# A change to a kernel

A Trainium2 kernel in raw Bass. Each change is traced through the code before it is run; then its result is given, and at the end why.

## The inputs

The reference program's inputs, by name, type and shape:

~~~text
x: float32 [4096, 64]
adj: float32 [4096, 4096]
L0_gnn_W: float32 [64, 64]
L0_gnn_b: float32 [64]
L1_gnn_W: float32 [64, 64]
L1_gnn_b: float32 [64]
L1_gnn_scale: float32 []
L1_gnn_Wq: float32 [64, 64]
L1_gnn_bq: float32 [64]
L1_gnn_scale_q: float32 []
L1_gnn_Wk: float32 [64, 64]
L1_gnn_bk: float32 [64]
L1_gnn_scale_k: float32 []
L1_gnn_att_bias: float32 []
L1_gnn_att_scale: float32 []
L2_gnn_weight: float32 [64, 64]
L2_gnn_bias: float32 [64]
L3_gnn_weight: float32 [64, 64]
L3_gnn_bias: float32 [64]
~~~

## The kernel

This version passes the check below. Parts that the changes do not touch are left out, as marked.

~~~python
import concourse.bass as bass
from concourse import mybir
from contextlib import ExitStack
# ... lines 4 to 9 stand in the diff
AX = mybir.AxisListType
N = 4096
D = 64
P = 128
T = N // P
BANK = 512
EPS = 1e-5
UNIT = 2 * BANK
HALF = N // 2
RING = 4
# ... lines 20 to 25 stand in the diff
MIN_NORM = 1e-15
BALL_FLOOR = 1e-6
KAPPA = 2.0 ** 39
ROWS = D + 3
QUART = N // 4
ROT = 3
RING2 = 6
# ... lines 33 to 41 stand in the diff
            return ctx.enter_context(nc.sbuf_tensor(name, shape, dt))
        named = {}
        def sem(name):
            if name not in named:
                named[name] = ctx.enter_context(nc.semaphore(name))
            return named[name]
        ring = sb("ring", [P, RING, HALF])
        ring2 = ring[:, :, :].rearrange("p r (u n) -> p (r u) n", u=2)
        X = sb("X", [P, T, D])
        H = sb("H", [P, T, D])
        Y = sb("Y", [P, T, ROWS])
        TA = sb("TA", [P, N])
        TB = sb("TB", [P, N])
        work = sb("work", [P, 12 * SLOT])
        PS = ctx.enter_context(nc.psum_tensor("PS", [P, 8 * BANK], F32))
        def slot(k, n=1):
            return work[:, k * SLOT:(k + n) * SLOT]
# ... lines 59 to 62 left out
        wbd = {k: sb(f"wbd_{k}", [P, P]) for k in ("l0", "l1", "q", "k", "w2", "w3")}
        BIASES = ("l0", "l1", "q", "k", "w2", "w3")
# ... lines 65 to 78 left out
        ystage = sb("ystage", [P, 4, D + 1])
        zstage = sb("zstage", [P, ROT, P])
        sstage = sb("sstage", [P, 4, 3 * D], BF16)
        kmask = sb("kmask", [P, 1])
        tri_above = sb("tri_above", [P, P], BF16)
        tri_rest = sb("tri_rest", [P, P], BF16)
        tm = {k: sb(f"time_{k}", [P, T]) for k in ("h", "q", "k")}
        cen = nodes(slot(10))
        sqr = nodes(slot(11))
        def grp(ap, g):
            return ap[:, g * TG:(g + 1) * TG]
        def over_c(v, g):
            return grp(v, g).unsqueeze(2).broadcast_to([P, TG, D])
        def banks(a, b):
            return PS[:, a * BANK:b * BANK]
        def z_of(first, g):
            return banks(first + 2 * g, first + 2 * g + 2).rearrange("p (t c) -> p t c", t=TG)
        q_hh, q_ll, k_hl = (slot(k).bitcast(F16) for k in range(3))
        HL = nodes(slot(5))
        HBq, HBk = nodes(slot(6)), nodes(slot(7))
        Q2 = slot(8).bitcast(F16).rearrange("p (t s c) -> p t s c", t=T, s=2)
        K2 = slot(9).bitcast(F16).rearrange("p (t s c) -> p t s c", t=T, s=2)
        att = slot(6).rearrange("p (k n) -> p k n", k=2)
        prob = slot(7, 2).rearrange("p (k n) -> p k n", k=4)
        def trio(first):
            return work[:, first * UNIT:(first + ROT) * UNIT].rearrange("p (k n) -> p k n", k=ROT)
        sqz, rin, sum_, rad, wgt = (trio(ROT * k) for k in range(5))
        kap_l = work[:, 15 * UNIT:17 * UNIT].bitcast(BF16)
# ... lines 107 to 116 stand in the diff
            if isinstance(j, tuple):
                it, k = j
                n0 = Q * T + k - back
# ... lines 120 to 122 left out
        def walk2(eng, step):
            for Q in range(4):
                for j in range(RING2):
                    step(Q, j)
                with eng.Fori(1, T // RING2) as it:
# ... lines 128 to 136 left out
        def prior(u, rot):
            return None if isinstance(u[1], int) and count(u) <= rot else count(u) - rot
        def loads2(u):
            return u[3] * 16 + 16
        def agg2_col(t):
            g, t = t // TG, t % TG
            return (2 + 3 * g + t // 7) * BANK + (t % 7) * (D + 1)
        def ring0(k):
            return ring[:, k, :] if k < RING else slot(k - RING)
        def u1(u):
# ... lines 147 to 166 stand in the diff
                    sp.dma_start(scal[:, :], scalars.partition_broadcast(P)).then_inc(sem("biases_loaded"), 16)
            for wname, wsrc in (("l0", w0_t), ("l1", w1_t), ("q", wq_t), ("k", wk_t), ("w2", w2), ("w3", w3)):
# ... lines 169 to 179 stand in the diff
                load(k, tile(k))
            with sp.Fori(1, 2 * T // RING) as it:
                for k in range(RING):
                    sp.wait_ge(sem("prob_ready"), (it * RING + (k - RING + 1)) * 2)
                    load(k, tile((it, k)))
            sp.wait_ge(sem("prob_ready"), 4 * T)
            def load2(Q, j):
                u = unit(Q, j, 0)
                if u is None:
                    return
                if prior(u, RING2) is not None:
                    sp.wait_ge(sem("rad_ready"), prior(u, RING2))
                sp.dma_start(ring2[:, u[2], :], adj_tiles[u[1], :, Q * QUART:(Q + 1) * QUART])\
# ... lines 193 to 210 stand in the diff
                sp.dma_start(grp(out_nodes, g), grp(X, g)).then_inc(sem("stored"), 16)
            sp.wait_ge(sem("stored"), 16 * G)
        @block.gpsimd
        def _(pool):
            chain = [0]
            def link(ins):
                chain[0] += 1
                ins.then_inc(sem("pool_chain"), 1)
                pool.wait_ge(sem("pool_chain"), chain[0])
# ... lines 220 to 224 left out
            link(nc.gpsimd.memset(ident[:, :], 0.0))
            link(nc.gpsimd.affine_select(out=ident[:, :], in_=ident[:, :], compare_op=ALU.not_equal, fill=1.0,
                                         base=0, pattern=[[-1, P]], channel_multiplier=1))
            nc.gpsimd.tensor_copy(identh[:, :], ident[:, :]).then_inc(sem("consts_ready"), 1)
            link(nc.gpsimd.memset(kmask[:, :], 0.0))
            link(nc.gpsimd.affine_select(out=kmask[:, :], in_=kmask[:, :], compare_op=ALU.not_equal, fill=KAPPA,
                                         base=-(D + 1), pattern=[[0, 1]], channel_multiplier=1))
# ... lines 232 to 265 stand in the diff
            def step2(Q, j):
                for u in ([unit(0, 0, 0)] if (Q, j) == (0, 0) else []) + [unit(Q, j, -1)]:
                    if u is None:
                        continue
                    if prior(u, ROT) is not None:
                        pool.wait_ge(sem("z_ready"), prior(u, ROT))
                    nc.gpsimd.tensor_copy(zstage[0:ROWS, u[2] % ROT, :], TA[0:ROWS, bass.ts(u[1], P)])\
                      .then_inc(sem("zstaged"), 1)
                u = unit(Q, j, 2)
                if u:
# ... lines 276 to 278 left out
                    if prior(u, ROT) is not None:
# ... lines 280 to 282 left out
                    if prior(u, ROT) is not None:
                        pool.wait_ge(sem("agg2_done"), prior(u, ROT))
                    nc.gpsimd.tensor_copy(ystage[:, k, :], Y[:, u[1], 0:D + 1]).then_inc(sem("ystaged"), 1)
            walk2(pool, step2)
            for g in range(G):
                pool.wait_ge(sem("ln_centred"), 4 * G)
                pool.wait_ge(sem("biases_loaded"), 16 * 7)
                nc.gpsimd.tensor_tensor(grp(X, g), grp(X, g), bias[:, 5:6, :].broadcast_to([P, TG, D]), ALU.add)\
                  .then_inc(sem("bias3_added"), 1)
            pool.wait_ge(sem("parts3_ready"), G)
# ... lines 293 to 306 stand in the diff
            def clear(first, last, signal=None):
                for b in range(first, last):
                    ins = mm(PS[:, b * BANK:(b + 1) * BANK], zeros[:, 0:P], zeros[:, :], start=True, stop=True)
                return ins
            def add(out_ap, lhsT, rhs):
                return mm(out_ap, lhsT, rhs, start=False, stop=True, skip_group_check=True)
            def to_nodes(rhs, g, dst, b=None):
                for a in (2 * g, 2 * g + 1):
                    if b is not None:
                        bias_rows(b, dst + a)
                    for q in range(4):
                        o = banks(dst + a, dst + a + 1).rearrange("p (r b c) -> p b r c", r=2, b=4)
                        ins = mm(o[:, q, :, :], TA[:, a * BANK + q * P:a * BANK + (q + 1) * P], rhs,
                                 start=b is None, stop=True, skip_group_check=True)
                return ins
            def bias_rows(b, bank):
                return mm(banks(bank, bank + 1).rearrange("p (t c) -> p t c", c=D), bones[0:96, :],
                          brow[0:96, b:b + 1, :].broadcast_to([96, BANK // D, D]), start=True, stop=True)
            def flip(src, g, dst):
                for u in range(g * TG // 2, (g + 1) * TG // 2):
                    ins = nc.tensor.transpose(PS[:, dst * BANK + u * P:dst * BANK + (u + 1) * P],
                                              src[:, 2 * u:2 * u + 2, :], ident[:, :])
                return ins
            def linear(w, b, g, dst):
                for a in (2 * g, 2 * g + 1):
                    if b is not None:
                        bias_rows(b, dst + a)
                    for u in range(4 * a, 4 * a + 4):
                        ins = mm(PS[:, dst * BANK + u * P:dst * BANK + (u + 1) * P], TA[:, u * P:(u + 1) * P], w,
                                 start=b is None, stop=True, skip_group_check=True)
                return ins
            def copied_out(name, n=1):
                pe.wait_ge(sem(f"{name}_a"), n)
# ... lines 340 to 358 stand in the diff
            to_nodes(wbd["l0"][:, :], 0, 4, 0).then_inc(sem("z0_ready"), 1)
            pe.wait_ge(sem("sums_out0_v"), 1)
            to_nodes(wbd["l0"][:, :], 1, 4, 0).then_inc(sem("z0_ready"), 1)
            pe.wait_ge(sem("deg_added"), 2 * T)
            for t in range(T):
                ins = mm(PS[:, t:t + 1], TB[:, t * P:(t + 1) * P], ones[:, :], start=True, stop=True)
            ins.then_inc(sem("deg_summed"), 1)
            pe.wait_ge(sem("deg_out"), 1)
            for g in range(G):
                pe.wait_ge(sem("feats_ready_l1"), g + 1)
                flip(H, g, 0).then_inc(sem("hT_ready"), 1)
                pe.wait_ge(sem("hT_out"), g + 1)
                linear(wbd["l1"][:, :], 1, g, 4).then_inc(sem("lin_h"), 1)
            for g in range(G):
                pe.wait_ge(sem("feats1_ready"), g + 1)
                flip(HL, g, 0).then_inc(sem("hlT_ready"), 1)
# ... lines 375 to 377 left out
            def fold(src, half, g, dst):
                o = banks(dst, dst + 2).bitcast(F16)
                for t in range(TG):
                    for r in range(2):
                        ins = nc.tensor.transpose(o[r * D:(r + 1) * D, t * P:(t + 1) * P], src[:, g * TG + t, half, :],
                                                  identh[:, :])
                return ins
            for g in range(G):
# ... lines 386 to 391 left out
                for t in range(TG):
                    ins = nc.tensor.transpose(o[:, t * P:(t + 1) * P], K2[:, g * TG + t, :, :], identh[:, :])
                ins.then_inc(sem("khl_ready"), 1)
# ... lines 395 to 399 left out
            def scores(k, u, n, first, jt):
# ... lines 401 to 403 left out
                for c in range(2):
# ... lines 405 to 407 left out
                    ins = mm(o, k_hl[:, bass.ts(jt, P)], q_ll[:, i0:i0 + BANK], start=False, stop=True)
                ins.then_inc(sem("scores_ready"), 1)
            def gather1(k, u, n):
                pe.wait_ge(sem("prob_ready"), n + 1)
                for c in range(2):
                    ins = add(PS[D * c:D * c + D, u * BANK:(u + 1) * BANK], ystage[:, k, 0:D],
                              prob[:, u, c * BANK:(c + 1) * BANK])
                ins.then_inc(sem("agg1_done"), 1)
            def turn1(it, peeled):
                for k in range(2):
                    jt = it * 2 + k
                    pe.wait_ge(sem("staged1"), it * 2 + (k + 1))
# ... lines 420 to 434 left out
            def flip_rows(src, g):
                for t in range(g * TG, (g + 1) * TG):
                    ins = nc.tensor.transpose(PS[0:ROWS, t * P:(t + 1) * P], src[:, t, :], ident[:, :])
# ... lines 438 to 450 left out
            def step2(Q, j):
                u = unit(Q, j, 0)
                if u:
# ... lines 454 to 457 left out
                    for c in range(2):
                        ins = mm(z_bank(k, c), zstage[0:ROWS, k, :], TB[0:ROWS, Q * QUART + c * BANK:Q * QUART + (c + 1) * BANK],
                                 start=True, stop=True)
                    ins.then_inc(sem("z_ready"), 1)
                u = unit(Q, j, 1)
                if u:
                    k = u[2] % ROT
                    pe.wait_ge(sem("sqz_ready"), count(u))
                    for c in range(2):
                        ins = add(z_bank(k, c), kap_l[0:ROWS, bass.ts(u[1], P)],
                                  kap_r[0:ROWS, u[0] * QUART + c * BANK:u[0] * QUART + (c + 1) * BANK])
                    ins.then_inc(sem("zk_ready"), 1)
                u = unit(Q, j, 4)
                if u:
# ... lines 472 to 474 left out
                    if isinstance(u[1], int) and u[1] == 0:
                        if u[0] > 0:
                            pe.wait_ge(sem("quarter_out"), u[0])
                        clear(0, 2)
                    for c in range(2):
                        ins = add(PS[0:D + 1, c * BANK:(c + 1) * BANK], ystage[:, k, :], wgt[:, k, c * BANK:(c + 1) * BANK])
                    ins.then_inc(sem("agg2_done"), 1)
            walk2(pe, step2)
            for g in range(G):
                pe.wait_ge(sem("quarter_out"), 2 * g + 2)
                for t in range(g * TG, (g + 1) * TG):
                    ins = mm(PS[:, agg2_col(t):agg2_col(t) + D + 1], TB[0:D + 1, t * P:(t + 1) * P], ident[0:D + 1, 0:D + 1],
                             start=True, stop=True)
                ins.then_inc(sem("agg2_nodes"), 1)
            for g in range(G):
# ... lines 490 to 494 left out
                linear(wbd["w2"][:, :], 4, g, 4).then_inc(sem("lin_w2"), 1)
            for g in range(G):
                pe.wait_ge(sem("feats_ready_l3"), g + 1)
                flip(H, g, 0).then_inc(sem("h3T_ready"), 1)
# ... lines 499 to 540 stand in the diff
            to_nodes(ident[:, :], 1, 0).then_inc(sem("agg3_nodes"), 1)
        @block.scalar
        def _(act):
            def one(name, out_ap, in_ap, func, wait, **kw):
                act.wait_ge(sem(wait[0]), wait[1])
                nc.scalar.activation(out_ap, in_ap, func, **kw).then_inc(sem(name), 1)
            def norm(L):
                for g in range(G):
                    one("ln_sq", grp(sqr, g), grp(cen, g), ACT.Square, ("ln_centred", L * G + g + 1))
                for g in range(G):
                    one("ln_sd", grp(st[2], g), grp(st[1], g), ACT.Sqrt, ("ln_var", L * G + g + 1))
            def flipped_out(name, g, ready):
# ... lines 553 to 558 stand in the diff
                flipped_out("hT_out", g, "hT_ready")
            def lorentz_squares(tag, first, g):
                act.wait_ge(sem(f"lin_{tag}"), g + 1)
                z = z_of(first, g)
# ... lines 563 to 566 left out
            def lorentz_root(tag, g):
                one(f"{tag}_root", grp(st[4], g), grp(st[3], g), ACT.Sqrt, (f"{tag}_ratio", g + 1))
# ... lines 569 to 580 left out
            for tag, src, dst in (("q", HBq, Q2), ("k", HBk, K2)):
                for g in range(G):
                    one(f"{tag}_high", grp(dst, g)[:, :, 0, :], grp(src, g), ACT.Copy, (f"{tag}_point", g + 1))
# ... lines 584 to 592 left out
            def sigm(u, n, first):
# ... lines 594 to 597 left out
                nc.scalar.activation(att[:, u % 2, :], PS[:, b * BANK:(b + 2) * BANK], ACT.Sigmoid,
                                     bias=att_sc[:, 2:3], scale=att_sc[:, 1:2]).then_inc(sem("att_ready"), 1)
# ... lines 600 to 615 left out
            def step2(Q, j):
# ... lines 617 to 639 left out
                if u:
                    k = u[2] % ROT
                    act.wait_ge(sem("lnr_ready"), count(u))
                    nc.scalar.activation(rin[:, k, :], rin[:, k, :], ACT.Exp, scale=-0.5).then_inc(sem("rin_ready"), 1)
                u = unit(Q, j, 5)
                if u and isinstance(u[1], int) and u[1] == T - 1:
                    act.wait_ge(sem("agg2_done"), count(u))
                    nc.scalar.activation(TB[0:D + 1, u[0] * QUART:(u[0] + 1) * QUART], PS[0:D + 1, 0:QUART], ACT.Copy)\
# ... lines 648 to 650 left out
            for g in range(G):
                for b in range(3):
                    n = min(7, TG - 7 * b)
                    t = g * TG + 7 * b
                    one("agg2_copied", Gn[:, t:t + n, :],
                        PS[:, agg2_col(t):agg2_col(t) + n * (D + 1)].rearrange("p (t c) -> p t c", t=n),
                        ACT.Copy, ("agg2_nodes", g + 1))
            for g in range(G):
                flipped_out("tanT_out", g, "tanT_ready")
            for g in range(G):
                one("v_sq", grp(sqr, g), z_of(4, g), ACT.Square, ("lin_w2", g + 1))
            for g in range(G):
                one("v_root", grp(st[2], g), grp(st[1], g), ACT.Sqrt, ("v_norm2", g + 1))
            for g in range(G):
                one("v_tanh", grp(st[4], g), grp(st[3], g), ACT.Tanh, ("v_norm", g + 1))
            norm(3)
            for g in range(G):
                flipped_out("h3T_out", g, "h3T_ready")
            for g in range(G):
# ... lines 670 to 690 stand in the diff
            chain = [0]
            def link(ins):
                chain[0] += 1
                ins.then_inc(sem("dve_chain"), 1)
                dve.wait_ge(sem("dve_chain"), chain[0])
            last = [0] * G
            def hold(g):
                dve.wait_ge(sem("dve_chain"), last[g])
            def chained(g, ins):
                chain[0] += 1
                last[g] = chain[0]
                ins.then_inc(sem("dve_chain"), 1)
            def rsqrt(name, v, root, before=0):
                for g in range(G):
                    dve.wait_ge(sem(name), before + g + 1)
# ... lines 706 to 712 left out
                for g in range(G):
                    hold(g)
                    chained(g, V.tensor_scalar(grp(st[9], g), grp(st[9], g), -0.5, 1.5, ALU.mult, ALU.add))
# ... lines 716 to 718 left out
            def norm(L, done, dst=H):
# ... lines 720 to 727 left out
                for g in range(G):
                    hold(g)
                    V.tensor_tensor(grp(cen, g), grp(X, g), over_c(st[0], g), ALU.add).then_inc(sem("ln_centred"), 1)
                if L == 1:
                    dve.wait_ge(sem("deg_summed"), 1)
                    V.tensor_scalar(deg[:, :], PS[:, 0:T], 1e-8, None, ALU.max).then_inc(sem("deg_out"), 1)
# ... lines 734 to 736 left out
                for g in range(G):
                    hold(g)
                    V.tensor_scalar(grp(st[1], g), grp(st[1], g), 1.0 / D, EPS, ALU.mult, ALU.add)\
# ... lines 740 to 744 left out
                     .then_inc(sem(done), 1)
            def copy_out(name, dst, src, ready):
                dve.wait_ge(sem(ready[0]), ready[1])
# ... lines 748 to 765 stand in the diff
            link(V.tensor_tensor(brem[:, :, :], bias[:, :, :], bcut[0][:, :, :], ALU.subtract))
            link(V.tensor_copy(bcut[1][:, :, :], brem[:, :, :]))
            link(V.tensor_tensor(bcut[2][:, :, :], brem[:, :, :], bcut[1][:, :, :], ALU.subtract))
            for k in range(3):
                V.tensor_copy(brow[32 * k:32 * k + 1, :, :], bcut[k][32 * k:32 * k + 1, :, :]).then_inc(sem("brow_ready"), 1)
            dve.wait_ge(sem("scales_ready"), 1)
# ... lines 772 to 777 stand in the diff
                chained(g, V.scalar_tensor_tensor(grp(X, g), z_of(4, g), 0.0, grp(X, g), ALU.max, ALU.add))
            norm(1, "feats_ready_l1")
            def lorentz_ratio(tag, scale, ssum, ssq):
# ... lines 781 to 783 left out
                for g in range(G):
                    dve.wait_ge(sem(f"{tag}_sig"), g + 1)
                    chained(g, V.tensor_scalar(grp(tm[tag], g), grp(tm[tag], g), scale, 1.1, ALU.mult, ALU.add))
# ... lines 787 to 794 left out
                for g in range(G):
                    hold(g)
                    V.scalar_tensor_tensor(grp(st[3], g), grp(ssq, g), -1.0, grp(ssum, g), ALU.add, ALU.mult)\
                     .then_inc(sem(f"{tag}_ratio"), 1)
            def lorentz_point(tag, first, dst, half, time_factor, done):
# ... lines 800 to 805 left out
                for g in range(G):
                    hold(g)
                    chained(g, V.tensor_tensor(grp(st[6], g), grp(st[6], g), grp(st[4], g), ALU.add))
                for g in range(G):
                    hold(g)
                    chained(g, V.scalar_tensor_tensor(grp(dst, g), z_of(first, g), half, over_c(st[6], g), ALU.mult, ALU.mult))
                for g in range(G):
                    hold(g)
                    if time_factor is None:
                        V.tensor_copy(grp(dst, g)[:, :, 0], grp(tm[tag], g)).then_inc(sem(done), 1)
                    else:
                        V.tensor_scalar(grp(dst, g)[:, :, 0], grp(tm[tag], g), *time_factor).then_inc(sem(done), 1)
# ... lines 818 to 823 stand in the diff
                for g in range(G):
                    dve.wait_ge(sem(f"{tag}_high"), g + 1)
                    V.tensor_tensor(grp(dst, g)[:, :, 1, :], grp(src, g), grp(dst, g)[:, :, 0, :], ALU.subtract)\
# ... lines 827 to 830 left out
            link(V.reciprocal(att_sc[:, 0:1], scal[:, 4:5]))
            link(V.tensor_scalar(att_sc[:, 0:1], att_sc[:, 0:1], 2.0, None, ALU.mult))
            link(V.tensor_scalar(att_sc[:, 1:2], att_sc[:, 0:1], top[:, 1:2], top[:, 2:3], ALU.mult, ALU.mult))
            V.tensor_scalar(att_sc[:, 2:3], att_sc[:, 0:1], scal[:, 3:4], None, ALU.add).then_inc(sem("att_scale_ready"), 1)
            for g in range(G):
                copy_out("qll_out", q_ll[:, g * HALF:(g + 1) * HALF], banks(4 + 2 * g, 6 + 2 * g).bitcast(F16),
                         ("qll_ready", g + 1))
            def product(u, n, s, loaded, first):
                dve.wait_ge(sem("att_ready"), n + 1)
                dve.wait_ge(sem(f"adj_loaded{s}"), loaded)
                if not first:
                    dve.wait_ge(sem("agg1_done"), n - 3)
                V.tensor_tensor(prob[:, u, :], att[:, u % 2, :], ring[:, s, (u % 2) * UNIT:(u % 2 + 1) * UNIT], ALU.mult)\
                 .then_inc(sem("prob_ready"), 1)
            def turn1(it, loaded, peeled):
                for k in range(2):
                    for u in range(4):
                        product(u, it * 8 + (4 * k + u), 2 * k + u // 2, loaded, peeled and k == 0)
# ... lines 849 to 887 left out
            for g in range(G):
                V.tensor_scalar(grp(Y, g)[:, :, D], grp(ysq, g), 1.0, None, ALU.add).then_inc(sem("y_one_plus"), 1)
# ... lines 890 to 914 left out
            for g in range(G):
                cols = slice(g * HALF, (g + 1) * HALF)
                dve.wait_ge(sem("zl_out_v" if g else "zl_out_a"), 1)
                V.tensor_copy(kap_l[0:ROWS, cols], TA[0:ROWS, cols]).then_inc(sem("kap_rows_ready"), 1)
# ... lines 919 to 972 left out
            for g in range(G):
                hold(g)
                dve.wait_ge(sem("ball_part"), g + 1)
                V.tensor_tensor(grp(cen, g), grp(cen, g), grp(sqr, g), ALU.add).then_inc(sem("tan_ready"), 1)
# ... lines 977 to 992 left out
            for g in range(G):
                hold(g)
                chained(g, V.tensor_tensor(grp(X, g), grp(X, g), grp(cen, g), ALU.add))
            norm(3, "feats_ready_l3")
            for g in range(G):
                dve.wait_ge(sem("part_a"), g + 1)
                V.scalar_tensor_tensor(grp(cen, g), z_of(4, g), W_SCALE, grp(S3, g)[:, :, 0, :], ALU.mult, ALU.subtract)\
                 .then_inc(sem("rest_a"), 1)
            for g in range(G):
# ... lines 1002 to 1019 stand in the diff
                V.tensor_tensor(grp(X, g), grp(X, g), z_of(0, g), ALU.add).then_inc(sem("result_ready"), 1)
ROOT_FLOOR = 1e-12
NORM2_FLOOR = 1e-30
def kernel(**inputs):
# ... lines 1024 to 1029 left out
    given = {
        "x": a["x"], "adj_t": a["adj"].T,
        "w0_t": a["L0_gnn_W"].T, "b0": a["L0_gnn_b"],
        "w1_t": a["L1_gnn_W"].T, "b1": a["L1_gnn_b"],
        "wq_t": a["L1_gnn_Wq"].T, "bq": a["L1_gnn_bq"],
        "wk_t": a["L1_gnn_Wk"].T, "bk": a["L1_gnn_bk"],
        "scalars": scalars,
        "w2": a["L2_gnn_weight"], "b2": a["L2_gnn_bias"],
        "w3": a["L3_gnn_weight"], "b3": a["L3_gnn_bias"],
    }
    nc = _bacc.Bacc("TRN2", target_bir_lowering=False, num_devices=1)
    arrays, args = {}, []
    for name, v in given.items():
# ... lines 1043 to 1048 stand in the diff
    return r.results[0]["out_x"]
~~~

## The check

Each version is built for the chip and then run in the instruction-level simulator with its race detector on. The run must end, and the outputs must be finite and agree with the reference within bounds. A version can fail by a data race, a semaphore race, a deadlock, NaN or inf, wrong values, a read of memory that it has not written, or a refusal by the build. The simulator fills memory that was never written with NaN and refuses most reads of bytes that still belong to an earlier tile.

## Change 1, to the kernel above

~~~diff
--- before.py
+++ after.py
@@ -4,6 +4,7 @@
 F32 = mybir.dt.float32
 BF16 = mybir.dt.bfloat16
 F16 = mybir.dt.float16
+U8 = mybir.dt.uint8
 I16 = mybir.dt.int16
 ALU = mybir.AluOpType
 ACT = mybir.ActivationFunctionType
@@ -20,6 +21,7 @@
 RING0 = 8
 G = 2
 TG = T // G
+CODES = 8
 SLOT = 2048
 CLIP = 1.0 - 1e-5
 TAU_MAX = 12.206062
@@ -33,9 +35,8 @@
 HALVES_TOP = 1024.0
 MAX_NEIGH = 100
 BF_STEP = 128.0
-BF_BASE = MAX_NEIGH * BF_STEP
 W_SCALE = 2.0 ** (127 - MAX_NEIGH)
-def graph_layers(nc, x, adj_t, w0_t, b0, w1_t, b1, wq_t, bq, wk_t, bk, scalars, w2, b2, w3, b3, out):
+def graph_layers(nc, x, adj_t, codes, w0_t, b0, w1_t, b1, wq_t, bq, wk_t, bk, scalars, w2, b2, w3, b3, out):
     ctx = ExitStack()
     with ctx:
         def sb(name, shape, dt=F32):
@@ -107,10 +108,13 @@
         kap_r = work[:, 17 * UNIT:19 * UNIT].bitcast(BF16)
         zi = work[:, 0:T * ROWS].rearrange("p (t c) -> p t c", t=T)
         Gn = work[:, 0:T * (D + 1)].rearrange("p (t c) -> p t c", t=T)
-        mask = slot(0, 2).bitcast(BF16).rearrange("p (k n) -> p k n", k=4)
+        mask = slot(4, 2).bitcast(BF16).rearrange("p (k n) -> p k n", k=4)
+        made = slot(6).bitcast(U8).rearrange("p (k n) -> p k n", k=4)
+        code = ring[:, 0:2, :].rearrange("p r n -> p (r n)").bitcast(U8).rearrange("p (k n) -> p k n", k=CODES)
         pw = slot(2, 2).bitcast(BF16).rearrange("p (k n) -> p k n", k=4)
         S3 = work[:, 4 * SLOT:4 * SLOT + 3 * SLOT // 2].bitcast(BF16).rearrange("p (t s c) -> p t s c", t=T, s=3)
         adj_tiles = adj_t.rearrange("(t p) n -> t p n", p=P)
+        code_tiles = codes.rearrange("(t p) n -> t p n", p=P)
         x_nodes = x.rearrange("(t p) c -> p t c", p=P)
         out_nodes = out.rearrange("(t p) c -> p t c", p=P)
         def unit(Q, j, back):
@@ -147,20 +151,24 @@
             return slice(u[1], u[1] + 1) if isinstance(u[1], int) else bass.ts(u[1], 1)
         LOADS0 = 16 * (2 * T // RING0)
         LOADS1 = LOADS0 + 16 * (2 * T // RING)
+        def LOADS2(k):
+            return LOADS1 if k < RING else LOADS0
         block = ctx.enter_context(nc.Block())
         @block.sync
         def _(sp):
             for g in range(G):
                 sp.dma_start(grp(X, g), grp(x_nodes, g)).then_inc(sem(f"x_loaded{g}"), 16)
-            def tile(s, turn=RING):
+            def tile0(h, jt):
+                return adj_tiles[jt, :, h * HALF:(h + 1) * HALF]
+            def tile(s):
                 if isinstance(s, int):
                     return adj_tiles[s // 2, :, (s % 2) * HALF:(s % 2 + 1) * HALF]
                 it, k = s
-                return adj_tiles[it * (turn // 2) + k // 2, :, (k % 2) * HALF:(k % 2 + 1) * HALF]
+                return adj_tiles[it * (RING // 2) + k // 2, :, (k % 2) * HALF:(k % 2 + 1) * HALF]
             def load(k, src):
                 sp.dma_start(ring[:, k, :], src).then_inc(sem(f"adj_loaded{k}"), 16)
             for k in range(RING0):
-                sp.dma_start(ring0(k), tile(k)).then_inc(sem(f"adj_loaded{k}"), 16)
+                sp.dma_start(ring0(k), tile0(0, T - 1 - k)).then_inc(sem(f"adj_loaded{k}"), 16)
                 if k == 1:
                     for n, bsrc in enumerate((b0, b1, bq, bk, b2, b3)):
                         sp.dma_start(bias[:, n, :], bsrc.partition_broadcast(P)).then_inc(sem("biases_loaded"), 16)
@@ -169,11 +177,19 @@
                 sp.wait_ge(sem("wbd_zeroed"), 6)
                 for r in range(2):
                     sp.dma_start(wbd[wname][r * D:(r + 1) * D, r * D:(r + 1) * D], wsrc).then_inc(sem("weights_loaded"), 16)
-            with sp.Fori(1, 2 * T // RING0) as it:
-                for k in range(RING0):
-                    sp.wait_ge(sem("agg0_done"), it * RING0 + (k - RING0 + 1))
-                    sp.wait_ge(sem("deg_added"), it * RING0 + (k - RING0 + 1))
-                    sp.dma_start(ring0(k), tile((it, k), RING0)).then_inc(sem(f"adj_loaded{k}"), 16)
+            def free0(s):
+                sp.wait_ge(sem("agg0_done"), s)
+                sp.wait_ge(sem("deg_added"), s)
+            for h in range(2):
+                if h:
+                    for k in range(RING0):
+                        free0(h * T + k - RING0 + 1)
+                        sp.dma_start(ring0(k), tile0(h, T - 1 - k)).then_inc(sem(f"adj_loaded{k}"), 16)
+                with sp.Fori(1, T // RING0) as it:
+                    for k in range(RING0):
+                        jt = it * (-RING0) + (T - 1 - k)
+                        free0(it * RING0 + (h * T + k - RING0 + 1))
+                        sp.dma_start(ring0(k), tile0(h, jt)).then_inc(sem(f"adj_loaded{k}"), 16)
             for k in range(RING):
                 sp.wait_ge(sem("agg0_done"), 2 * T - RING0 + k + 1)
                 sp.wait_ge(sem("deg_added"), 2 * T - RING0 + k + 1)
@@ -193,18 +209,22 @@
                   .then_inc(sem(f"adj2_loaded{u[2]}"), 16)
             walk2(sp, load2)
             sp.wait_ge(sem("rad_ready"), 4 * T)
+            for k in range(4):
+                sp.wait_ge(sem(f"codes_stored{k}"), 2 * T // 4 * 16)
             def load3(h, jt, k):
-                sp.dma_start(ring[:, k, :], adj_tiles[jt, :, h * HALF:(h + 1) * HALF])\
+                sp.dma_start(code[:, k, :], code_tiles[jt, :, h * HALF:(h + 1) * HALF])\
                   .then_inc(sem(f"adj_loaded{k}"), 16)
             for h in range(2):
-                for k in range(RING):
+                for k in range(CODES):
                     if h:
-                        sp.wait_ge(sem("mask_ready"), h * T + k - RING + 1)
+                        sp.wait_ge(sem("pw_ready_a"), h * T + k - CODES + 1)
+                        sp.wait_ge(sem("pw_ready_v"), h * T + k - CODES + 1)
                     load3(h, T - 1 - k, k)
-                with sp.Fori(1, T // RING) as it:
-                    for k in range(RING):
-                        jt = it * (-RING) + (T - 1 - k)
-                        sp.wait_ge(sem("mask_ready"), it * RING + (h * T + k - RING + 1))
+                with sp.Fori(1, T // CODES) as it:
+                    for k in range(CODES):
+                        jt = it * (-CODES) + (T - 1 - k)
+                        sp.wait_ge(sem("pw_ready_a"), it * CODES + (h * T + k - CODES + 1))
+                        sp.wait_ge(sem("pw_ready_v"), it * CODES + (h * T + k - CODES + 1))
                         load3(h, jt, k)
             for g in range(G):
                 sp.wait_ge(sem("result_ready"), g + 1)
@@ -232,34 +252,37 @@
             nc.gpsimd.affine_select(out=kmask[:, :], in_=kmask[:, :], compare_op=ALU.not_equal, fill=-KAPPA,
                                     base=-(D + 2), pattern=[[0, 1]], channel_multiplier=1)\
               .then_inc(sem("consts_ready"), 1)
-            link(nc.gpsimd.memset(tri_above[:, :], -BF_STEP))
+            link(nc.gpsimd.memset(tri_above[:, :], -1.0))
             link(nc.gpsimd.affine_select(out=tri_above[:, :], in_=tri_above[:, :], compare_op=ALU.is_ge, fill=0.0,
                                          base=0, pattern=[[-1, P]], channel_multiplier=1))
-            nc.gpsimd.affine_select(out=tri_above[:, :], in_=tri_above[:, :], compare_op=ALU.not_equal, fill=BF_BASE,
+            nc.gpsimd.affine_select(out=tri_above[:, :], in_=tri_above[:, :], compare_op=ALU.not_equal, fill=float(MAX_NEIGH),
                                     base=0, pattern=[[-1, P]], channel_multiplier=1).then_inc(sem("consts_ready"), 1)
-            link(nc.gpsimd.memset(tri_rest[:, :], -BF_STEP))
+            link(nc.gpsimd.memset(tri_rest[:, :], -1.0))
             link(nc.gpsimd.affine_select(out=tri_rest[:, :], in_=tri_rest[:, :], compare_op=ALU.is_ge, fill=0.0,
                                          base=0, pattern=[[1, P]], channel_multiplier=-1))
             nc.gpsimd.affine_select(out=tri_rest[:, :], in_=tri_rest[:, :], compare_op=ALU.not_equal,
-                                    fill=-BF_STEP - BF_BASE, base=0, pattern=[[-1, P]], channel_multiplier=1)\
+                                    fill=-1.0 - MAX_NEIGH, base=0, pattern=[[-1, P]], channel_multiplier=1)\
               .then_inc(sem("consts_ready"), 1)
-            for layer, feats in ((0, H), (1, HL)):
-                pool.wait_ge(sem(f"feats{layer}_ready"), 1)
-                if layer:
-                    pool.wait_ge(sem("agg0_done"), 2 * T)
+            for h in range(2):
+                pool.wait_ge(sem("feats0_ready"), G)
                 for k in range(2):
-                    nc.gpsimd.tensor_copy(ystage[:, k, 0:D], feats[:, k, 0:D]).then_inc(sem(f"staged{layer}"), 1)
-                for first, last in ((1, TG // 2), (TG // 2, T // 2)):
-                  if first > 1:
-                    pool.wait_ge(sem(f"feats{layer}_ready"), G)
-                  with pool.Fori(first, last) as it:
+                    if h:
+                        pool.wait_ge(sem("agg0_done"), h * T + k - 1)
+                    nc.gpsimd.tensor_copy(ystage[:, k, 0:D], H[:, T - 1 - k, :]).then_inc(sem("staged0"), 1)
+                with pool.Fori(1, T // 2) as it:
                     for k in range(2):
-                        if layer == 0:
-                            pool.wait_ge(sem("agg0_done"), it * 4 + (2 * k - 2))
-                        else:
-                            pool.wait_ge(sem("agg1_done"), it * 8 + (4 * k - 4))
-                        nc.gpsimd.tensor_copy(ystage[:, k, 0:D], feats[:, it * 2 + k, 0:D])\
-                          .then_inc(sem(f"staged{layer}"), 1)
+                        jt = it * (-2) + (T - 1 - k)
+                        pool.wait_ge(sem("agg0_done"), it * 2 + (h * T + k - 1))
+                        nc.gpsimd.tensor_copy(ystage[:, k, 0:D], H[:, jt, :]).then_inc(sem("staged0"), 1)
+            pool.wait_ge(sem("feats1_ready"), 1)
+            pool.wait_ge(sem("agg0_done"), 2 * T)
+            for k in range(2):
+                nc.gpsimd.tensor_copy(ystage[:, k, 0:D], HL[:, k, :]).then_inc(sem("staged1"), 1)
+            pool.wait_ge(sem("feats1_ready"), G)
+            with pool.Fori(1, T // 2) as it:
+                for k in range(2):
+                    pool.wait_ge(sem("agg1_done"), it * 8 + (4 * k - 4))
+                    nc.gpsimd.tensor_copy(ystage[:, k, 0:D], HL[:, it * 2 + k, :]).then_inc(sem("staged1"), 1)
             pool.wait_ge(sem("zl_out_a"), 1)
             pool.wait_ge(sem("zl_out_v"), 1)
             pool.wait_ge(sem("agg1_done"), 4 * T)
@@ -293,14 +316,15 @@
             for h in range(2):
                 for k in range(4):
                     if h:
-                        pool.wait_ge(sem("agg3_done"), 2 * (h * T + k - 4 + 1))
+                        pool.wait_ge(sem("agg3_done"), h * T + k - 4 + 1)
                     nc.gpsimd.tensor_copy(sstage[:, k, :].rearrange("p (s c) -> p s c", s=3), S3[:, T - 1 - k, :, :])\
                       .then_inc(sem("staged3"), 1)
                 with pool.Fori(1, T // 4) as it:
                     for k in range(4):
                         jt = it * (-4) + (T - 1 - k)
-                        pool.wait_ge(sem("agg3_done"), it * 8 + 2 * (h * T + k - 4 + 1))
-                        nc.gpsimd.tensor_copy(sstage[:, k, :].rearrange("p (s c) -> p s c", s=3), S3[:, jt, :, :]).then_inc(sem("staged3"), 1)
+                        pool.wait_ge(sem("agg3_done"), it * 4 + (h * T + k - 4 + 1))
+                        nc.gpsimd.tensor_copy(sstage[:, k, :].rearrange("p (s c) -> p s c", s=3), S3[:, jt, :, :])\
+                          .then_inc(sem("staged3"), 1)
         @block.tensor
         def _(pe):
             mm = nc.tensor.matmul
@@ -340,19 +364,35 @@
                 pe.wait_ge(sem(f"{name}_v"), n)
             pe.wait_ge(sem("consts_ready"), 7)
             clear(0, 4)
-            def tile0(k, loaded, staged):
-                pe.wait_ge(sem("staged0"), staged)
-                for half in range(2):
-                    s = 2 * k + half
-                    pe.wait_ge(sem(f"adj_loaded{s}"), loaded)
-                    for c in range(4):
-                        cc = 4 * half + c
-                        ins = add(PS[D * (cc % 2):D * (cc % 2) + D, (cc // 2) * BANK:(cc // 2 + 1) * BANK],
-                                  ystage[:, k % 2, 0:D], ring0(s)[:, c * BANK:(c + 1) * BANK])
-                    ins.then_inc(sem("agg0_done"), 1)
-            with pe.Fori(0, 2 * T // RING0) as it:
-                for k in range(RING0 // 2):
-                    tile0(k, it * 16 + 16, it * (RING0 // 2) + (k + 1))
+            def tile0(h, s, k, loaded, first):
+                pe.wait_ge(sem("staged0"), s + 1)
+                pe.wait_ge(sem(f"adj_loaded{k}"), loaded)
+                for c in range(4):
+                    ins = add(PS[D * (c % 2):D * (c % 2) + D, (2 * h + c // 2) * BANK:(2 * h + c // 2 + 1) * BANK],
+                              ystage[:, k % 2, 0:D], ring0(k)[:, c * BANK:(c + 1) * BANK])
+                ins.then_inc(sem("agg0_done"), 1)
+                for u in range(2):
+                    if not first:
+                        pe.wait_ge(sem("codes_made"), s * 2 + (u - 1))
+                        counts((k - 1) % 4, u, tri_rest[:, :])
+                    if u == 0:
+                        pe.wait_ge(sem("mask_ready"), s + 1)
+                    counts(k % 4, u, tri_above[:, :]).then_inc(sem("counts_ready"), 1)
+            def counts(k, u, lhsT):
+                for c in range(2):
+                    ins = add(PS[:, (4 + 2 * u + c) * BANK:(5 + 2 * u + c) * BANK], lhsT,
+                              mask[:, k, u * UNIT + c * BANK:u * UNIT + (c + 1) * BANK])
+                return ins
+            for h in range(2):
+                if h:
+                    pe.wait_ge(sem("codes_made"), 2 * T * h)
+                clear(4, 8)
+                for k in range(RING0):
+                    tile0(h, h * T + k, k, (h * T // RING0 + 1) * 16, k == 0)
+                with pe.Fori(1, T // RING0) as it:
+                    for k in range(RING0):
+                        tile0(h, it * RING0 + (h * T + k), k, it * 16 + (h * T // RING0 + 1) * 16, False)
+            pe.wait_ge(sem("codes_made"), 4 * T)
             pe.wait_ge(sem("weights_loaded"), 16 * 12)
             pe.wait_ge(sem("brow_ready"), 3)
             pe.wait_ge(sem("sums_out0_a"), 1)
@@ -499,42 +539,23 @@
                 pe.wait_ge(sem("h3T_out"), g + 1)
                 linear(wbd["w3"][:, :], None, g, 4).then_inc(sem("lin_w3"), 1)
             pe.wait_ge(sem("parts3_ready"), G)
-            def counts(k, u, lhsT):
-                for c in range(2):
-                    ins = add(PS[:, (2 * u + c) * BANK:(2 * u + c + 1) * BANK], lhsT,
-                              mask[:, k, u * UNIT + c * BANK:u * UNIT + (c + 1) * BANK])
-                return ins
-            def gather3(h, k, u):
-                b = 4 + 2 * h + u
-                for part in range(3):
-                    for c in range(2):
-                        ins = add(PS[D * c:D * c + D, b * BANK:(b + 1) * BANK], sstage[:, k, part * D:(part + 1) * D],
-                                  pw[:, k, u * UNIT + c * BANK:u * UNIT + (c + 1) * BANK])
-                return ins
-            def step3(h, s, k, first):
+            def step3(h, s, k):
+                pe.wait_ge(sem("staged3"), s + 1)
                 for u in range(2):
-                    if not first:
-                        pe.wait_ge(sem("pw_ready"), s * 2 + (u - 1))
-                        counts((k - 1) % 4, u, tri_rest[:, :])
-                    pe.wait_ge(sem("mask_ready"), s + 1)
-                    counts(k, u, tri_above[:, :]).then_inc(sem("counts_ready"), 1)
-                    if not first:
-                        pe.wait_ge(sem("staged3"), s)
-                        gather3(h, (k - 1) % 4, u).then_inc(sem("agg3_done"), 1)
+                    pe.wait_ge(sem("pw_ready_v" if u else "pw_ready_a"), s + 1)
+                    b = 4 + 2 * h + u
+                    for part in range(3):
+                        for c in range(2):
+                            ins = add(PS[D * c:D * c + D, b * BANK:(b + 1) * BANK], sstage[:, k, part * D:(part + 1) * D],
+                                      pw[:, k, u * UNIT + c * BANK:u * UNIT + (c + 1) * BANK])
+                ins.then_inc(sem("agg3_done"), 1)
+            clear(4, 8)
             for h in range(2):
-                if h:
-                    pe.wait_ge(sem("pw_ready"), 2 * T * h)
-                clear(0, 4)
-                clear(4 + 2 * h, 6 + 2 * h)
                 for k in range(4):
-                    step3(h, h * T + k, k, k == 0)
+                    step3(h, h * T + k, k)
                 with pe.Fori(1, T // 4) as it:
                     for k in range(4):
-                        step3(h, it * 4 + (h * T + k), k, False)
-                for u in range(2):
-                    pe.wait_ge(sem("pw_ready"), 2 * T * (h + 1) - 1 + u)
-                    pe.wait_ge(sem("staged3"), T * (h + 1))
-                    gather3(h, 3, u).then_inc(sem("agg3_done"), 1)
+                        step3(h, it * 4 + (h * T + k), k)
             pe.wait_ge(sem("sums_out3_a"), 1)
             to_nodes(ident[:, :], 0, 0).then_inc(sem("agg3_nodes"), 1)
             pe.wait_ge(sem("sums_out3_v"), 1)
@@ -553,6 +574,21 @@
                 one(name, TA[:, g * UNIT:(g + 1) * UNIT], PS[:, g * UNIT:(g + 1) * UNIT], ACT.Copy, (ready, g + 1))
             norm(0)
             one("scales_ready", esc[:, :], scal[:, 0:3], ACT.Exp, ("biases_loaded", 16 * 7))
+            def make_code(h, s, k, jt, stored):
+                for u in range(2):
+                    act.wait_ge(sem("counts_ready"), s * 2 + (u + 1))
+                    if u == 0 and stored is not None:
+                        act.wait_ge(sem(f"codes_stored{k}"), stored)
+                    nc.scalar.activation(made[:, k, u * UNIT:(u + 1) * UNIT], PS[:, (4 + 2 * u) * BANK:(6 + 2 * u) * BANK],
+                                         ACT.Relu).then_inc(sem("codes_made"), 1)
+                act.wait_ge(sem("codes_made"), s * 2 + 2)
+                act.dma_start(code_tiles[jt, :, h * HALF:(h + 1) * HALF], made[:, k, :]).then_inc(sem(f"codes_stored{k}"), 16)
+            for h in range(2):
+                for k in range(4):
+                    make_code(h, h * T + k, k, T - 1 - k, h * T * 4 if h else None)
+                with act.Fori(1, T // 4) as it:
+                    for k in range(4):
+                        make_code(h, it * 4 + (h * T + k), k, it * (-4) + (T - 1 - k), it * 16 + h * T * 4)
             one("sums_out0_a", TA[:, 0:UNIT], PS[:, 0:UNIT], ACT.Copy, ("agg0_done", 2 * T))
             norm(1)
             for g in range(G):
@@ -670,21 +706,18 @@
                 one("part_a", grp(S3, g)[:, :, 0, :], z_of(4, g), ACT.Copy, ("lin_w3", g + 1), scale=W_SCALE)
             for g in range(G):
                 one("part_b", grp(S3, g)[:, :, 1, :], grp(cen, g), ACT.Copy, ("rest_a", g + 1))
-            def power(h, s, k, u, first):
-                act.wait_ge(sem("counts_ready"), s * 2 + (u + 1))
+            def power(s, k, slot, loaded, first):
+                act.wait_ge(sem(f"adj_loaded{slot}"), loaded)
                 if not first:
-                    act.wait_ge(sem("agg3_done"), s * 2 + (u - 7))
-                nc.scalar.activation(pw[:, k, u * UNIT:(u + 1) * UNIT].bitcast(I16), PS[:, u * UNIT:(u + 1) * UNIT], ACT.Relu)\
-                  .then_inc(sem("pw_ready"), 1)
-            for h in range(2):
-                for k in range(4):
-                    for u in range(2):
-                        power(h, h * T + k, k, u, h == 0)
-                with act.Fori(1, T // 4) as it:
-                    for k in range(4):
-                        for u in range(2):
-                            power(h, it * 4 + (h * T + k), k, u, False)
-            one("sums_out3_a", TA[:, 0:UNIT], PS[:, 4 * BANK:6 * BANK], ACT.Copy, ("agg3_done", 4 * T))
+                    act.wait_ge(sem("agg3_done"), s - 3)
+                nc.scalar.activation(pw[:, k, 0:UNIT].bitcast(I16), code[:, slot, 0:UNIT], ACT.Copy, scale=BF_STEP)\
+                  .then_inc(sem("pw_ready_a"), 1)
+            for k in range(CODES):
+                power(k, k % 4, k, LOADS2(k) + 16, k < 4)
+            with act.Fori(1, 2 * T // CODES) as it:
+                for k in range(CODES):
+                    power(it * CODES + k, k % 4, k, it * 16 + (LOADS2(k) + 16), False)
+            one("sums_out3_a", TA[:, 0:UNIT], PS[:, 4 * BANK:6 * BANK], ACT.Copy, ("agg3_done", 2 * T))
         @block.vector
         def _(dve):
             V = nc.vector
@@ -748,18 +781,6 @@
                 V.tensor_copy(dst, src).then_inc(sem(name), 1)
             norm(0, "feats0_ready")
             link(V.memset(TB[:, :], 0.0))
-            def add_deg(s, loaded, before):
-                dve.wait_ge(sem(f"adj_loaded{s}"), loaded)
-                if before is not None:
-                    dve.wait_ge(sem("deg_added"), before)
-                half = s % 2
-                V.tensor_tensor(TB[:, half * HALF:(half + 1) * HALF], TB[:, half * HALF:(half + 1) * HALF], ring0(s), ALU.add)\
-                 .then_inc(sem("deg_added"), 1)
-            for s in range(RING0):
-                add_deg(s, 16, s - 1 if s >= 2 else None)
-            with dve.Fori(1, 2 * T // RING0) as it:
-                for s in range(RING0):
-                    add_deg(s, it * 16 + 16, it * RING0 + (s - 1))
             dve.wait_ge(sem("biases_loaded"), 16 * 7)
             link(V.memset(brow[:, :, :], 0.0))
             link(V.tensor_copy(bcut[0][:, :, :], bias[:, :, :]))
@@ -772,6 +793,21 @@
             link(V.tensor_scalar(top[:, :], esc[:, :], 1.1, 1.0 / HALVES_TOP, ALU.add, ALU.mult))
             link(V.reciprocal(inv_top[:, :], top[:, :]))
             link(V.tensor_scalar(half_top[:, :], inv_top[:, :], 0.5, None, ALU.mult))
+            def tile0(h, s, k, loaded, first):
+                dve.wait_ge(sem(f"adj_loaded{k}"), loaded)
+                if not first:
+                    dve.wait_ge(sem("counts_ready"), s * 2 - 4)
+                V.tensor_scalar(mask[:, k % 4, :], ring0(k), 0.0, None, ALU.not_equal).then_inc(sem("mask_ready"), 1)
+                if not (isinstance(s, int) and s == 0):
+                    dve.wait_ge(sem("deg_added"), s)
+                V.tensor_tensor(TB[:, h * HALF:(h + 1) * HALF], TB[:, h * HALF:(h + 1) * HALF], ring0(k), ALU.add)\
+                 .then_inc(sem("deg_added"), 1)
+            for h in range(2):
+                for k in range(RING0):
+                    tile0(h, h * T + k, k, (h * T // RING0 + 1) * 16, h == 0 and k < 4)
+                with dve.Fori(1, T // RING0) as it:
+                    for k in range(RING0):
+                        tile0(h, it * RING0 + (h * T + k), k, it * 16 + (h * T // RING0 + 1) * 16, False)
             copy_out("sums_out0_v", TA[:, UNIT:2 * UNIT], PS[:, UNIT:2 * UNIT], ("agg0_done", 2 * T))
             for g in range(G):
                 dve.wait_ge(sem("z0_ready"), g + 1)
@@ -818,6 +854,8 @@
             lorentz_ratio("h", esc[:, 0:1], st[1], st[2])
             lorentz_point("h", 4, HL, 0.5, None, "feats1_ready")
             lorentz_ratio("q", esc[:, 1:2], st[1], st[2])
+            for k in range(4):
+                dve.wait_ge(sem(f"codes_stored{k}"), 2 * T // 4 * 16)
             lorentz_point("q", 4, HBq, half_top[:, 1:2], (inv_top[:, 1:2], -1.0, ALU.mult, ALU.mult), "q_point")
             lorentz_ratio("k", esc[:, 2:3], st[7], st[8])
             def low(tag, src, dst):
@@ -1002,18 +1040,18 @@
                 dve.wait_ge(sem("part_b"), g + 1)
                 V.tensor_tensor(grp(S3, g)[:, :, 2, :], grp(cen, g), grp(S3, g)[:, :, 1, :], ALU.subtract)\
                  .then_inc(sem("parts3_ready"), 1)
-            def make_mask(s, k, loaded, first):
-                dve.wait_ge(sem(f"adj_loaded{k}"), loaded)
+            def power(s, k, slot, loaded, first):
+                dve.wait_ge(sem(f"adj_loaded{slot}"), loaded)
                 if not first:
-                    dve.wait_ge(sem("agg3_done"), s * 2 - 6)
-                V.tensor_scalar(mask[:, k, :], ring[:, k, :], 0.0, None, ALU.not_equal).then_inc(sem("mask_ready"), 1)
-            for h in range(2):
-                for k in range(4):
-                    make_mask(h * T + k, k, LOADS1 + 16 * (h * T // 4 + 1), h == 0)
-                with dve.Fori(1, T // 4) as it:
-                    for k in range(4):
-                        make_mask(it * 4 + (h * T + k), k, it * 16 + (LOADS1 + 16 * (h * T // 4 + 1)), False)
-            copy_out("sums_out3_v", TA[:, UNIT:2 * UNIT], PS[:, 6 * BANK:8 * BANK], ("agg3_done", 4 * T))
+                    dve.wait_ge(sem("agg3_done"), s - 3)
+                V.tensor_scalar(pw[:, k, UNIT:2 * UNIT].bitcast(I16), code[:, slot, UNIT:2 * UNIT], BF_STEP, None, ALU.mult)\
+                 .then_inc(sem("pw_ready_v"), 1)
+            for k in range(CODES):
+                power(k, k % 4, k, LOADS2(k) + 16, k < 4)
+            with dve.Fori(1, 2 * T // CODES) as it:
+                for k in range(CODES):
+                    power(it * CODES + k, k % 4, k, it * 16 + (LOADS2(k) + 16), False)
+            copy_out("sums_out3_v", TA[:, UNIT:2 * UNIT], PS[:, 6 * BANK:8 * BANK], ("agg3_done", 2 * T))
             for g in range(G):
                 dve.wait_ge(sem("agg3_nodes"), g + 1)
                 dve.wait_ge(sem("bias3_added"), g + 1)
@@ -1043,6 +1081,7 @@
         v = _np.ascontiguousarray(v)
         arrays[f"in_{name}"] = v
         args.append(nc.dram_tensor(f"in_{name}", v.shape, mybir.dt.from_np(v.dtype), kind="ExternalInput").ap())
+    args.insert(2, nc.dram_tensor("codes", (N, N), U8, kind="Internal").ap())
     args.append(nc.dram_tensor("out_x", (N, D), F32, kind="ExternalOutput").ap())
     graph_layers(nc, *args)
     r = _run(nc, [arrays], core_ids=[0])
~~~

### Trace

1. The hunks, in order.
- Names and views: `U8`, `CODES = 8`, `BF_BASE` removed, a `codes` DRAM argument; `mask` moves to slots 4-5, `made` takes slot 6, `code` takes ring rows 0-1.
- Sync: layer 0 loads run by half, tiles descending; `load3` reads `codes` into eight slots.
- Pool: triangle constants divided by 128; layer 0 staging from `H` descending, twice; layer 1 staging separate; `agg3_done` thresholds halved.
- PE: `tile0` interleaves aggregation (banks 0-3) with counts (banks 4-7); `step3` only gathers.
- ACT: `make_code` writes `made` and stores it; `power` converts columns 0-1023.
- DVE: `tile0` makes masks and degree sums after the bias work; a wait on `codes_stored`; `power` converts columns 1024-2047.
- Host: `args.insert(2, ...)`.

2. Sizes and operands. A slot is 2048 fp32, 8192 bytes. `mask` has 16384 bytes, 4 x 2048 bf16. `made` has 8192 bytes, 4 x 2048 uint8. `code` has 16384 bytes, 8 x 2048. ACT reads PSUM and writes uint8 to SBUF; the Trainium skill restricts narrow writes only into PSUM. The last conversions are uint8 SBUF to int16 SBUF on ACT and DVE, with no PSUM operand. The arguments become x, adj_t, codes, w0_t, matching the signature.

3. Layer 0 loads. With T = 32, tile s uses slot s % 8 and row tile 31-(s % 32). First trip: `T - 1 - k` gives 31..24. In the Fori, it=3, k=7 gives 31-7-24 = 0. Thresholds: s=8 waits for 1, s=32 (h=1, k=0) waits for 25, s=63 waits for 56; each is s-7, so tile s-8 is released. There are 64 loads over 8 slots, hence 128 per semaphore, which is LOADS0. PE and DVE wait for `(h * T // RING0 + 1) * 16`: 16 for s=0, 80 for s=32, and 3*16+80 = 128 at the end.

4. Can a load overwrite a slot whose mask read is still running? `agg0_done` comes before the PE's `mask_ready` wait, so it does not cover that read. `deg_added` does: the degree add follows the mask op on DVE, which the Trainium skill's TensorE page lists as strict FIFO. Its VectorE page says the next op starts only after the pipe empties, except an op not held. The mask op's input has been consumed in queue order before the add reads the same slot and completes, and the load waits for that add.

5. Mask reuse. `dve.wait_ge(sem("counts_ready"), s * 2 - 4)`: s=4 waits for 4. Mask 0 is last read by `counts((k - 1) % 4, u, tri_rest)` at step 1, followed by the increments to 3 and 4. s=32 waits for 60; tile 28's last read is at step 29, which ends at 60. s=35 waits for 66, past tile 31's only read, which ends at 64. Each wait suits the tile it frees.

6. Counts banks. Step s, unit u waits for `codes_made >= s * 2 + (u - 1)`: s=1, u=0 needs 1 and u=1 needs 2, precisely ACT's reads of tile 0. ACT waits for `s * 2 + (u + 1)`. While ACT reads banks 4-5, PE can write only 6-7 or 0-3. At h=1 the clear waits for 64, all reads of half 0. Before layer 0's linear writes banks 4 onward, PE waits for 128. No bank collision remains. `clear` uses start=True over all 128 partitions, so later adds accumulate properly.

7. Values. `tri_above` plus `tri_rest` is -1 everywhere, the diagonal being 100-101. A neighbour therefore sees 100 minus the neighbours counted before it; a non-neighbour sees at most 0 and Relu gives 0. Codes lie in 0..100 and fit uint8 exactly. Times 128 gives at most 12800, the same int16 pattern that the old constants made. Row order stays descending.

8. Staging. Pool copies `H[:, T - 1 - k, :]`; s=2 waits for `agg0_done` 1, s=32 for 31, s=63 for 62, each s-1, so tile s-2 has left the buffer. PE waits for s+1. Feature tile and adjacency tile agree. Could DVE rewrite H early? Layer 1's norm depends on `z0_ready`, hence on `agg0_done` 64, hence on all staging.

9. Degree sum. Consecutive adds now hit the same half of TB, and each waits `deg_added >= s`, the previous add. For s=0 the linked memset has completed. The total is 64, which PE expects.

10. Code stores. ACT waits `codes_made` s*2+2 before its DMA, so both halves have landed in `made`. Reuse: it=1 waits 16; h=1 starts at 128, after eight stores of that slot; it=7, h=1 waits 240. One store per semaphore is in flight. The total is 256, matching `2 * T // 4 * 16`. `HBq` and later `att` share slot 6: DVE waits for 256 on all four before `lorentz_point("q")`, and `att` follows q's products. `HL` in slot 5 is written after `lin_h`, which follows every count on PE.

11. Layer 3 loads. Sync waits for 256 on each store semaphore before any DRAM read, and all 64 half-tiles were written. Ring reuse is behind `rad_ready` 4T, as in the former load. Slots 0-3 start at 384 and slots 4-7 at 128; `LOADS2` picks these. Both powers wait 400 or 144 first, then add 16 per trip. A refill waits for both `pw_ready_a` and `pw_ready_v` at s-7, so neither reader remains and one load per semaphore is pending.

12. Is `pw` written before layer 2 is finished with slots 2-3? ACT reaches `power` after `part_b`, which needs `rest_a` and thus layer 3's linear; DVE reaches it after issuing `parts3_ready`. S3 in slots 4-5.5 is separate from `pw`.

13. Gather. `power` waits `agg3_done` s-3: s=4 waits for 1, s=63 for 60, freeing tile s-4. Pool uses the same rule: h=1, k=0 waits 29. PE waits for staging s+1 and each half's conversion. `clear(4, 8)` follows `parts3_ready` G, after all reads of `lin_w3`. The final copies wait for 64, and each step increments once after both units.

14. Deadlock. DVE's layer 0 now starts after `scales_ready`; ACT issues that before `make_code`, and the biases load without depending on layer 0. The count cycle mask, counts, codes, next counts advances one tile at a time. Lines 59-78 are partly left out, so other aliases of slots 4-6 cannot be checked.

15. Weighing. The riskiest new access is reusing slot 6 for `HBq` while code stores may still read it; the four DVE waits for 256 close it. The mask read of the ring is covered by `deg_added`. No printed line leads to a fault, so the forecast is that the version passes.

Verdict before the run: it passes the check (chance of passing: 84 in 100).

### Result

The version passed the check.

## Why change 1 passed

A near version failed with a semaphore race:

~~~text
SemaphoreRace: Activation (I-4909) waits for semaphore $124 codes_stored >= 16, which can be met by Activation (I-4873) (incremented it to 16) and also by Activation (I-4891) (incremented it to 64): on hardware the wait may pass after either.
~~~

From that version to this one (the hunks that bear on the fault; 4 others are left out):

~~~diff
--- before.py
+++ after.py
@@ -212,5 +210,6 @@
             walk2(sp, load2)
             sp.wait_ge(sem("rad_ready"), 4 * T)
-            sp.wait_ge(sem("codes_stored"), 2 * T * 16)
+            for k in range(4):
+                sp.wait_ge(sem(f"codes_stored{k}"), 2 * T // 4 * 16)
             def load3(h, jt, k):
                 sp.dma_start(code[:, k, :], code_tiles[jt, :, h * HALF:(h + 1) * HALF])\
@@ -574,19 +575,19 @@
             norm(0)
             one("scales_ready", esc[:, :], scal[:, 0:3], ACT.Exp, ("biases_loaded", 16 * 7))
-            def make_code(h, s, k, jt, first):
+            def make_code(h, s, k, jt, stored):
                 for u in range(2):
                     act.wait_ge(sem("counts_ready"), s * 2 + (u + 1))
-                    if u == 0 and not first:
-                        act.wait_ge(sem("codes_stored"), s * 16 - 48)
+                    if u == 0 and stored is not None:
+                        act.wait_ge(sem(f"codes_stored{k}"), stored)
                     nc.scalar.activation(made[:, k, u * UNIT:(u + 1) * UNIT], PS[:, (4 + 2 * u) * BANK:(6 + 2 * u) * BANK],
                                          ACT.Relu).then_inc(sem("codes_made"), 1)
                 act.wait_ge(sem("codes_made"), s * 2 + 2)
-                act.dma_start(code_tiles[jt, :, h * HALF:(h + 1) * HALF], made[:, k, :]).then_inc(sem("codes_stored"), 16)
+                act.dma_start(code_tiles[jt, :, h * HALF:(h + 1) * HALF], made[:, k, :]).then_inc(sem(f"codes_stored{k}"), 16)
             for h in range(2):
                 for k in range(4):
-                    make_code(h, h * T + k, k, T - 1 - k, h == 0)
+                    make_code(h, h * T + k, k, T - 1 - k, h * T * 4 if h else None)
                 with act.Fori(1, T // 4) as it:
                     for k in range(4):
-                        make_code(h, it * 4 + (h * T + k), k, it * (-4) + (T - 1 - k), False)
+                        make_code(h, it * 4 + (h * T + k), k, it * (-4) + (T - 1 - k), it * 16 + h * T * 4)
             one("sums_out0_a", TA[:, 0:UNIT], PS[:, 0:UNIT], ACT.Copy, ("agg0_done", 2 * T))
             norm(1)
@@ -854,4 +855,6 @@
             lorentz_point("h", 4, HL, 0.5, None, "feats1_ready")
             lorentz_ratio("q", esc[:, 1:2], st[1], st[2])
+            for k in range(4):
+                dve.wait_ge(sem(f"codes_stored{k}"), 2 * T // 4 * 16)
             lorentz_point("q", 4, HBq, half_top[:, 1:2], (inv_top[:, 1:2], -1.0, ALU.mult, ALU.mult), "q_point")
             lorentz_ratio("k", esc[:, 2:3], st[7], st[8])
~~~

The weak place is `made`: four code stores can be in flight at once, and ACT overwrites a slot four tiles later. This version gives each slot its own semaphore, `sem(f"codes_stored{k}")`. The count wanted is that of all the slot's earlier stores: 16 at tile 4, 128 at tile 32, 240 for the last tile of each slot. The wait precedes the next store on that slot, so one store per semaphore is outstanding and only its completion meets the count.

The near version had one `codes_stored` and waited `s * 16 - 48`, which is 16 at tile 4, with nothing ordering four stores across engines. Its message says the wait for 16 can be met by I-4873 and also by I-4891, likely the stores of tiles 0 and 3. Passing on another store's increments would let ACT overwrite slot 0 while its store may still read it on another engine. The rule stands in the message and in the Trainium skill's DMA page: nothing orders DMAs across engines, and unordered stores that a wait does not all count need semaphores of their own. Harm on a chip was not run.

The totals agree: 64 stores over four slots give 16 each, 256 per semaphore. Sync waits for that before reading `codes`, and DVE before `lorentz_point("q", ...)` writes `HBq` over `made`.

The trace in hindsight. The forecast was right. Step 10 decided it: "One store per semaphore is in flight", with waits of 16, 128 and 240 and a total of 256, all of which recount. That is precisely the property the near version lacked. Step 15 ranked the reuse of slot 6 for `HBq` as riskiest; the near fault lay in the store semaphore, which step 10 had already closed. Step 4 settled the ring reuse without a `mask_ready` wait from the engine order on DVE; the simulator passed it, and a chip run is not run. Step 14 left open other aliases of slots 4 to 6 in lines left out; the pass reports no race there.

To carry over. When a change stores several buffers by DMA and reuses them in turn, check that each in-flight buffer has its own semaphore, unless every increment that a wait does not count is ordered after the wait or after the increments it counts, and that its wait counts all earlier stores of that buffer. Check the final total before another tensor takes the bytes or a load reads the DRAM.
